# A change to a kernel

A Trainium2 kernel in raw Bass. Each change is traced through the code before it is run; then its result is given, and at the end why.

## The inputs

From the reference program:

~~~python
kernel_name = 'mk_decoder_preln_d2_seqx_r8_05be36'
~~~

The reference program's inputs, by name, type and shape:

~~~text
x: float32 [16, 64, 256]
ctx_1024: float32 [16, 64, 128]
mask_BxS2_bf1: bool [16, 64]
L0_attn_W_in: float32 [1280, 256]
L0_attn_W_dt: float32 [512, 128]
L0_attn_b_dt: float32 [512]
L0_attn_conv_w: float32 [512, 1, 4]
L0_attn_conv_b: float32 [512]
L0_attn_A_log: float32 [512, 16]
L0_attn_D_param: float32 [512]
L0_attn_W_out: float32 [256, 512]
L0_xattn_Wq: float32 [256, 2048]
L0_xattn_Wk: float32 [128, 2048]
L0_xattn_Wv: float32 [128, 2048]
L0_xattn_Wo: float32 [2048, 256]
L0_xattn_gq: float32 [128]
L0_xattn_gk: float32 [128]
L0_ffn_w_router: float32 [2, 256]
L0_ffn_w_fc: float32 [2, 1024, 256]
L0_ffn_w_proj: float32 [2, 256, 1024]
L1_attn_Wqkv: float32 [768, 256]
L1_attn_b_qkv: float32 [768]
L1_attn_Wout: float32 [256, 256]
L1_attn_b_out: float32 [256]
L1_xattn_Wq: float32 [256, 2048]
L1_xattn_Wk: float32 [128, 1024]
L1_xattn_Wv: float32 [128, 1024]
L1_xattn_Wo: float32 [2048, 256]
L1_ffn_w_gate: float32 [1024, 256]
L1_ffn_w_up: float32 [1024, 256]
L1_ffn_w_down: float32 [256, 1024]
~~~

## The kernel

This version passes the check below. Parts that the changes do not touch are left out, as marked.

~~~python
from contextlib import ExitStack
import concourse.bass as bass
from concourse import mybir
F32 = mybir.dt.float32
BF16 = mybir.dt.bfloat16
U8 = mybir.dt.uint8
ALU = mybir.AluOpType
ACT = mybir.ActivationFunctionType
AX = mybir.AxisListType
B, S, D = 16, 64, 256
TOK = B * S
NT = TOK // 128
KH = D // 128
HALF = TOK // 2
EPS = 1e-5
DI, DXB, DST, DCONV, DTR = 512, 64, 16, 4, 128
NK = DI // 128
CD, HD, NH = 128, 128, 16
NKV = 8
HID = 1024
HB = HID // 128
HDS = D // NH
M_X, M_B, M_C, M_DT = DI, 2 * DI, 2 * DI + DXB, 3 * DI + DXB
M_COLS = M_DT + DTR
MAGIC = 1.5 * 2.0 ** 23
NEG = -1e30
QSCALE = float(HD) ** -0.5
LOG1P_SPLIT = 2.0 ** -8
class Counted:
    def __init__(self, sem):
        self.sem, self.n = sem, 0
    def on(self, ins):
        ins.then_inc(self.sem, 1)
        self.n += 1
        return ins
def work_turns(order):
    seen, turns = {"act": 0, "dve": 0}, {}
    for w, (job, by) in enumerate(order):
        seen[by] += 1
        turns[job] = (w, by, seen[by])
    return turns
def program(nc, io, out):
    ctx = ExitStack()
    with ctx:
        def sb(name, shape, dt=F32):
            return ctx.enter_context(nc.sbuf_tensor(name, shape, dt))
        sems = {}
        def sem(name):
            if name not in sems:
                sems[name] = ctx.enter_context(nc.semaphore(name))
            return sems[name]
# ... lines 52 to 63 left out
        small = sb("small", [128, 160])
        head_mask = sb("head_mask", [128, 8])
        a_log = sb("a_log", [128, NK, DST])
        mpar = sb("mpar", [128, NK, 8])
        qkb = sb("qkb", [128, 4])
        ps = ctx.enter_context(nc.psum_tensor("ps", [128, 8, 512], F32))
        region = {"A": sb("region_a", [128, 48 * 256]), "B": sb("region_b", [128, 48 * 256]),
                  "C": sb("region_c", [128, 64 * 256])}
        m_rows = [nc.dram_tensor(f"m_rows{k}", (128, TOK), F32).ap() for k in range(NK)]
        def view(name, kb, shape, dt=F32, rows=128):
            size = 4 if dt == F32 else 2 if dt == BF16 else 1
            n = 1
            for d in shape:
                n *= d
            a = int(kb * 256)
            words = n * size // 4
            v = region[name][0:rows, a:a + words]
            if dt != F32:
                v = v.bitcast(dt)
            if len(shape) == 2:
                v = v.rearrange("p (a b) -> p a b", b=shape[1])
            if len(shape) == 3:
                v = v.rearrange("p (a b c) -> p a b c", b=shape[1], c=shape[2])
            return v
        eps_col = small[:, 0:1]
        one_col = small[:, 1:2]
        gq_col, gk_col, g_col = small[:, 3:4], small[:, 4:5], small[:, 5:6]
        m_win = view("B", 0, [KH, M_COLS])
        m_wdt = view("B", 14, [DI])
        m_wout = view("B", 16, [NK, D])
        m_sb = view("B", 20, [2, TOK], BF16, 96)
        m_rowsT = [view("B", 24 + 4 * i, [TOK]) for i in range(2)]
        m_cb = [view("B", 32, [TOK]), view("B", 36, [TOK]), view("C", 12, [TOK])]
        m_part = [view("B", 40 + 2 * i, [TOK], BF16) for i in range(3)]
        m_rest, m_dtl, m_e, m_ln, m_dtx, m_acc = [view("A", 4 * i, [TOK]) for i in range(6)]
        m_da = [view("C", 4 * i, [B, S]) for i in range(2)]
        m_h = [view("C", kb, [TOK]) for kb in (8, 16, 20)]
        m_hc = [view("C", 24 + 4 * i, [TOK]) for i in range(2)]
        m_u = view("C", 32, [NK, TOK])
        m_delta = [view("C", 48 + 4 * i, [B, S]) for i in range(2)]
        m_du = view("C", 56, [TOK])
        m_zs = view("C", 60, [TOK])
# ... lines 106 to 161 left out
        def tiles2(a):
            return ps[:, a, :].rearrange("p (t n) -> p t n", t=2)
        def pair(a):
            return ps[:, a:a + 2, :].rearrange("p a n -> p (a n)")
        def spread(col8):
            return col8.unsqueeze(2).to_broadcast([128, NT, S])
        def proj_no(what, k):
            if what == "low rank":
                return 1
            if what == "B":
                return 2
            if k == 0 and what != "z":
                return {"u": 3, "C": 4, "dt": 5}[what]
            if what == "z":
                return 9 + 4 * k if k < NK - 1 else 6 + 4 * k
            return 5 + 4 * (k - 1) + {"dt": 1, "u": 2, "C": 3}[what]
        PROJ_PAIR = {"u": 4, "C": 6, "dt": 0}
        def proj_pair(what, k):
            return PROJ_PAIR[what] if k == 0 and what != "z" else 6
        def head_order(layer):
            order = [(("wvo", i, 0), "dve") for i in range(NH // 2)]
            if layer == 1:
                order += [(("wqk", i, 0), "act") for i in range(NH // 2)]
            for i in range(NH // 2 + 1):
                if i < NH // 2:
                    for a in range(2):
                        order += [(("q", 2 * i + a, c), "act") for c in range(2)]
                        if layer == 0:
                            order += [(("k", 2 * i + a, c), "act") for c in range(2)]
                            order += [(("ss", 2 * i + a, c), "act") for c in range(2)]
                            order += [(("qn", 2 * i + a, 0), "act")]
                if i >= 1:
                    order += [(("pT", i - 1, a), "dve") for a in range(2)]
                    order += [(("o", i - 1, n), "act") for n in range(4)]
            return order
        TURNS = [work_turns(head_order(0)), work_turns(head_order(1))]
        block = ctx.enter_context(nc.Block())
        @block.sync
        def _(sp):
            def load(dst, src, name):
                sp.dma_start(dst, src).then_inc(sem(name), 16)
            for g in range(4):
                load(x[:, 2 * g:2 * g + 2, :], io["x"][:, 2 * g:2 * g + 2, :], f"ld_rows{g}")
            for k in range(KH):
                load(m_win[:, k, :], io["m_win"][:, k, :], "ld_m")
            for dst, name in ((ident, "ident"), (ones, "ones"), (identb, "identb"), (sel_b, "sel_b"),
                              (a_log, "a_log"), (mpar, "mpar"), (head_mask, "head_mask")):
                load(dst[:], io[name], "ld_const")
            load(small[:, 3:5], io["g"], "ld_const")
            load(qkb[:, :], io["a_bqk"], "ld_const")
            load(m_wdt, io["m_wdt"], "ld_m")
            load(m_wout, io["m_wout"], "ld_m")
            load(wvT, io["x0_wvT"], "ld_x0")
            load(wo, io["x0_wo"], "ld_x0")
            load(ctxT[:, :], io["ctxT"], "ld_x0")
            load(ctxn[:, :, :], io["ctxn"], "ld_x0")
            def store_rows(k):
                sp.wait_ge(sem("m_cT"), k + 1)
                sp.dma_start(m_rows[k], m_rowsT[k % 2]).then_inc(sem("st_rows"), 16)
            sp.wait_ge(sem("m_parts"), 1)
            for part in range(3):
                for a in range(2):
                    load(m_sb[32 * part:32 * part + 32, a, :], m_part[part][32 * a:32 * a + 32, :], "ld_sb")
            store_rows(0)
            for u in range(NK * DST):
                k, n = u // DST, u % DST
                if n == 0:
                    sp.wait_ge(sem("st_rows"), 16 * (k + 1))
                if n == DST - 3 and k < NK - 1:
                    store_rows(k + 1)
                if u >= 3:
                    sp.wait_ge(sem("m_hc"), u - 2)
                load(m_cb[u % 3], m_rows[k][8 * n:8 * n + 8].partition_broadcast(DST), f"ld_cb{u % 3}")
            sp.wait_ge(sem("m_delta"), NK)
            sp.wait_ge(sem("m_u"), NK)
            load(wq, io["x0_wq"], "ld_x0")
            load(wk, io["x0_wk"], "ld_x0")
            sp.wait_ge(sem("ln_xn"), 2 * NT)
            for name, dst in (("f_router", f_router), ("f_fc", f_fc), ("f_proj", f_proj)):
                load(dst, io[name], "ld_f")
            load(a_wqkv, io["a_wqkv"], "ld_a")
            load(a_wout, io["a_wout"], "ld_a")
            sp.wait_ge(sem("ln_xn"), 3 * NT)
            load(a_bias, io["a_bias"], "ld_a")
            load(a_bv, io["a_bv"].partition_broadcast(128), "ld_a")
            load(a_bo, io["a_bo"].partition_broadcast(128), "ld_a")
            for name, dst in (("x1_wvT", wvT1), ("x1_wo", wo1), ("x1_wqT", wqT1), ("x1_wkT", wkT1)):
                load(dst, io[name], "ld_x1")
            sp.wait_ge(sem("ln_xn"), 4 * NT)
            for i, name in enumerate(("t_gate", "t_up", "t_down")):
                load(t_w[i], io[name], "ld_t")
            sp.wait_ge(sem("ln_xn"), 5 * NT)
            load(mask_u8, io["mask"].partition_broadcast(128), "ld_x1m")
            for t in range(NT):
                sp.wait_ge(sem("y_done"), t + 1)
                sp.dma_start(out[:, t, :], x[:, t, :]).then_inc(sem("st_out"), 16)
            sp.wait_ge(sem("st_out"), 16 * NT)
        @block.gpsimd
        def _(pool):
            step = Counted(sem("pool_step"))
            for u in range(NK * DST):
                pool.wait_ge(sem("m_scan"), u + 1)
                pool.wait_ge(sem(f"ld_cb{u % 3}"), 16 * (u // 3 + 1))
                if u >= 2:
                    pool.wait_ge(sem("m_y"), u - 1)
                pool.tensor_tensor(m_hc[u % 2], m_h[u % 3], m_cb[u % 3], ALU.mult).then_inc(sem("m_hc"), 1)
            for h in range(NH):
                pool.wait_ge(sem("a_qk"), 8)
                if h >= 2:
                    pool.wait_ge(sem("a_s"), h - 1)
                pool.tensor_scalar(a_qm[h % 2], a_q[:, h // 8, :], head_mask[:, h % 8:h % 8 + 1], None,
                                   ALU.mult).then_inc(sem("a_qm"), 1)
            pool.wait_ge(sem("t_ws"), 1)
            for i in range(3):
                step.on(pool.tensor_scalar(t_w[i], t_w[i], small[:, 19 + i:20 + i], 1.0, ALU.mult, ALU.min))
                pool.wait_ge(step.sem, step.n)
                step.on(pool.tensor_scalar(t_w[i], t_w[i], -1.0, MAGIC, ALU.max, ALU.add))
                pool.wait_ge(step.sem, step.n)
                pool.tensor_scalar(t_wq[i], t_w[i], MAGIC, None, ALU.subtract).then_inc(sem("t_wq"), 1)
        @block.scalar
        def _(act):
            step = Counted(sem("act_step"))
            def after(ins):
                step.on(ins)
                act.wait_ge(step.sem, step.n)
            def norm_rows(ln, transposed=True):
                for g in range(4):
                    act.wait_ge(sem("ln_var"), 4 * ln + g + 1)
                    r = rstd[:, 2 * g:2 * g + 2]
                    after(act.activation(r, mv[:, 2 * g:2 * g + 2, 1], ACT.Ln, bias=eps_col))
                    act.activation(r, r, ACT.Exp, scale=-0.5).then_inc(sem("ln_rstd"), 1)
                if transposed:
                    for g in range(4):
                        act.wait_ge(sem("ln_tr"), 4 * ln + g + 1)
                        act.activation(xnT[:, :, 256 * g:256 * g + 256], tiles2(g), ACT.Copy)\
                            .then_inc(sem("ln_T"), 1)
            def exp_tables():
                act.preload_act_table_set("natural_log_exp_and_others")
# ... lines 300 to 303 left out
            act.activation(a_log[:, :, :], a_log[:, :, :], ACT.Exp).then_inc(sem("m_aexp"), 1)
            def done(what, k):
                act.wait_ge(sem("m_proj"), proj_no(what, k))
                return pair(proj_pair(what, k))
            def part0(src, rows):
                act.activation(m_part[0][0:rows], src[0:rows], ACT.Copy).then_inc(sem("m_p0"), 1)
            def part1(rows):
                act.wait_ge(sem("m_r1"), 1)
                act.activation(m_part[1][0:rows], m_rest[0:rows], ACT.Copy).then_inc(sem("m_p1"), 1)
            def c_rows(k):
                src = done("C", k)
                if k >= 2:
                    act.wait_ge(sem("st_rows"), 16 * (k - 1))
                act.activation(m_rowsT[k % 2], src, ACT.Copy).then_inc(sem("m_cT"), 1)
            def step_in(k):
                src = done("dt", k)
                if k == 0:
                    act.wait_ge(sem("m_b2"), 1)
                else:
                    act.wait_ge(sem("m_delta"), k)
                act.activation(m_dtx, src, ACT.Identity, bias=mpar[:, k, 7:8])
                act.activation(m_e, src, ACT.Abs, bias=mpar[:, k, 7:8]).then_inc(sem("m_ax"), 1)
            def step_log(k):
                act.wait_ge(sem("m_ax"), k + 1)
                after(act.activation(m_e, m_e, ACT.Exp, scale=-1.0))
                act.activation(m_ln, m_e, ACT.Ln, bias=one_col).then_inc(sem("m_ln"), 1)
            def channels(k):
                act.wait_ge(sem("m_conv"), k + 1)
                act.activation(m_u[:, k, :], m_acc, ACT.Silu, bias=mpar[:, k, 4:5]).then_inc(sem("m_u"), 1)
            act.wait_ge(sem("m_proj"), 1)
            act.activation(m_dtl, pair(0), ACT.Copy).then_inc(sem("m_dtl"), 1)
            act.wait_ge(sem("m_proj"), 2)
            part0(pair(2), 64)
            c_rows(0)
            part1(64)
            step_in(0)
            step_log(0)
            channels(0)
            exp_tables()
            for u in range(NK * DST):
                k, n = u // DST, u % DST
                if n == 0:
                    act.wait_ge(sem("m_delta"), k + 1)
                if u >= 2:
                    act.wait_ge(sem("m_scan"), u - 1)
                act.activation(m_da[n % 2][:, :, 1:S], m_delta[k % 2][:, :, 1:S], ACT.Exp,
                               scale=a_log[:, k, n:n + 1]).then_inc(sem("m_da"), 1)
                if k < NK - 1:
                    if n == 2:
                        step_in(k + 1)
                    if n == 3:
                        step_log(k + 1)
                    if n == 10:
                        c_rows(k + 1)
                    if n == DST - 1:
                        channels(k + 1)
                if n == DST - 1:
                    z = done("z", k)
                    act.wait_ge(sem("m_yg"), k)
                    if k < NK - 1:
                        act.wait_ge(sem("m_delta"), k + 2)
                    act.activation(m_zs, z, ACT.Silu).then_inc(sem("m_zs"), 1)
                    exp_tables()
            def cross(layer):
                turns, tag = TURNS[layer], f"x{layer}"
                filled, freed = sem(tag + "_filled"), sem(tag + "_free_act")
                def bank(job):
                    w = turns[job][0]
                    act.wait_ge(filled, w + 1)
                    return ps[:, 6 + w % 2, :]
# ... lines 374 to 378 left out
                def exps(i):
                    act.wait_ge(sem(tag + "_shift"), i + 1)
                    act.activation(sm_e, sm_t, ACT.Exp).then_inc(sem(tag + "_exp"), 1)
# ... lines 382 to 391 left out
                def keys(h):
                    if h >= 1:
                        act.wait_ge(sem("x0_kT"), 2 * h)
                    for c in range(2):
                        cs = slice(c * HALF, c * HALF + HALF)
                        b = bank(("k", h, c))
                        act.activation(k_sq[:, cs], b, ACT.Square)
                        act.activation(k_gain[:, cs], b, ACT.Copy, scale=g_col).then_inc(freed, 1)
# ... lines 400 to 468 left out
            for t in range(NT + 1):
# ... lines 470 to 476 left out
                if t >= 1:
                    act.wait_ge(sem("t_htr"), t)
                    act.activation(t_hqT, ps[:, 4, :].bitcast(BF16).rearrange("p (k n) -> p k n", k=HB),
                                   ACT.Copy).then_inc(sem("t_hT"), 1)
        @block.tensor
        def _(pe):
            def norm_rows(ln):
                for g in range(4):
                    pe.wait_ge(sem("ln_xn"), 8 * ln + 2 * g + 2)
                    for k in range(KH):
                        for a in range(2):
                            last = pe.transpose(tiles2(g)[:, k, 128 * a:128 * a + 128],
                                                xn[:, 2 * g + a, 128 * k:128 * k + 128], ident[:, :])
                    last.then_inc(sem("ln_tr"), 1)
                pe.wait_ge(sem("ln_T"), 4 * ln + 4)
            pe.wait_ge(sem("ld_const"), 144)
            norm_rows(0)
            pe.wait_ge(sem("ld_m"), 64)
            def project(pair_at, lhs, rows=128, rhs=None, halves=KH, cs=(0, 1)):
                for c in cs:
                    for k in range(halves):
                        last = pe.matmul(ps[0:rows, pair_at + c, :], lhs(k),
                                         (rhs if rhs is not None else xnT[:, k, :])[:, c * HALF:c * HALF + HALF],
                                         start=(k == 0), stop=(k == halves - 1))
                if cs[-1] == 1:
                    last.then_inc(sem("m_proj"), 1)
            def steps(k):
                project(proj_pair("dt", k), lambda _: m_wdt[:, 128 * k:128 * k + 128], 128, m_dtl, 1)
            def columns(what, k, cs=(0, 1)):
                a = {"u": M_X, "C": M_C, "z": 0}[what] + 128 * k
                project(proj_pair(what, k), lambda kh: m_win[:, kh, a:a + 128], cs=cs)
            project(0, lambda k: m_win[:, k, M_DT:M_COLS])
            project(2, lambda k: m_win[:, k, M_B:M_C], 64)
            columns("u", 0)
            columns("C", 0)
            pe.wait_ge(sem("m_dtl"), 1)
            steps(0)
            def put_b(u):
                if u == 0:
                    pe.wait_ge(sem("m_ax"), 1)
                    pe.wait_ge(sem("ld_sb"), 96)
                else:
                    pe.wait_ge(sem("m_dbu"), u)
                for c in range(2):
                    last = pe.matmul(ps[:, c, :], sel_b[:, u % 32, :], m_sb[:, u // 32, c * HALF:c * HALF + HALF],
                                     start=True, stop=True)
                last.then_inc(sem("m_b"), 1)
            def add_state(u):
                k, n = u // DST, u % DST
                pe.wait_ge(sem("m_hc"), u + 1)
                if u == 0:
                    pe.wait_ge(sem("m_conv"), 1)
                elif n == 0:
                    pe.wait_ge(sem("m_yd"), k)
                for c in range(2):
                    last = pe.matmul(ps[:, 4 + c, :], ident[:, :], m_hc[n % 2][:, c * HALF:c * HALF + HALF],
                                     start=(n == 0), stop=(n == DST - 1))
                last.then_inc(sem("m_y"), 1)
            put_b(0)
            for u in range(NK * DST):
# ... lines 537 to 541 left out
                if k < NK - 1:
                    if n == 1:
                        if k == 0:
                            pe.wait_ge(sem("m_cT"), 1)
                        else:
                            pe.wait_ge(sem("m_zs"), k)
                        steps(k + 1)
                    if n in (3, 4):
                        pe.wait_ge(sem("m_ax"), k + 2)
                        columns("u", k + 1, (n - 3,))
                    if n in (7, 9):
                        pe.wait_ge(sem("m_conv"), k + 2)
                        columns("C", k + 1, ((n - 7) // 2,))
                if n in (12, 14):
                    if k < NK - 1:
                        pe.wait_ge(sem("m_cT"), k + 2)
                    else:
                        pe.wait_ge(sem("m_zs"), k)
                    columns("z", k, ((n - 12) // 2,))
            add_state(NK * DST - 1)
            pe.wait_ge(sem("m_yg"), NK)
            for t in range(NT):
                for k in range(NK):
                    last = pe.matmul(tiles2(t // 2)[:, t % 2, :], m_u[:, k, 128 * t:128 * t + 128], m_wout[:, k, :],
                                     start=(k == 0), stop=(k == NK - 1))
                last.then_inc(sem("m_out"), 1)
            def cross(layer):
                turns, tag = TURNS[layer], f"x{layer}"
                by_turn = {w: (by, n) for w, by, n in turns.values()}
                pe.wait_ge(sem("ld_" + tag), 96 if layer == 0 else 64)
                def bank(job):
                    w = turns[job][0]
                    if w >= 2:
                        by, n = by_turn[w - 2]
                        pe.wait_ge(sem(f"{tag}_free_{by}"), n)
                    return ps[:, 6 + w % 2, :]
# ... lines 578 to 595 left out
                def queries(h):
                    for c in range(2):
                        b = bank(("q", h, c))
                        for k in range(KH):
                            w = wq[:, k, HD * h:HD * h + HD] if layer == 0 else wqk[:, h, k, :]
                            last = pe.matmul(b, w, xnT[:, k, c * HALF:c * HALF + HALF],
                                             start=(k == 0), stop=(k == KH - 1))
                        last.then_inc(filled, 1)
                def keys(h):
                    for c in range(2):
                        b = bank(("k", h, c))
                        pe.matmul(b, wk[:, HD * h:HD * h + HD], ctxT[:, c * HALF:c * HALF + HALF],
                                  start=True, stop=True).then_inc(filled, 1)
# ... lines 609 to 638 left out
                def turn_probs(i):
                    pe.wait_ge(sem(tag + "_p"), i + 1)
                    for a in range(2):
                        b = bank(("pT", i, a))
                        for m in range(4):
                            c = 8 * a + 2 * m
                            last = pe.transpose(b[:, 128 * m:128 * m + 128],
                                                sm_t[:, c:c + 2, :].rearrange("p a b -> p (a b)"), ident[:, :])
                        last.then_inc(filled, 1)
# ... lines 648 to 829 left out
        def _(dve):
            step = Counted(sem("dve_step"))
            def after(ins):
                step.on(ins)
                dve.wait_ge(step.sem, step.n)
            def norm_rows(ln, ready=None):
                def scale(g):
                    dve.wait_ge(sem("ln_rstd"), 4 * ln + g + 1)
                    for t in (2 * g, 2 * g + 1):
                        dve.tensor_scalar(xn[:, t, :], x[:, t, :], mv[:, t, 0:1], rstd[:, t:t + 1],
                                          ALU.subtract, ALU.mult).then_inc(sem("ln_xn"), 1)
                for g in range(4):
                    if ln == 0:
                        dve.wait_ge(sem(f"ld_rows{g}"), 16)
                    if ready is not None:
                        dve.wait_ge(ready[0], ready[1][g])
                        after(dve.tensor_tensor(x[:, 2 * g:2 * g + 2, :], tiles2(g), x[:, 2 * g:2 * g + 2, :],
                                                ALU.add))
                    for t in (2 * g, 2 * g + 1):
                        last = dve.bn_stats(stats[:, t, :], x[:, t, :])
                    after(last)
                    for t in (2 * g, 2 * g + 1):
                        last = dve.bn_aggr(mv[:, t, :], stats[:, t, :])
                    last.then_inc(sem("ln_var"), 1)
                    if g >= 1:
                        scale(g - 1)
                scale(3)
            dve.memset(eps_col, EPS)
            dve.memset(one_col, 1.0).then_inc(sem("ready"), 1)
            norm_rows(0)
            for i in range(2):
                after(dve.memset(m_da[i][:, :, 0:1], 0.0))
            dve.wait_ge(sem("ld_const"), 144)
            dve.tensor_scalar(mpar[:, :, 7:8], mpar[:, :, 6:7], 2.0, None, ALU.mult).then_inc(sem("m_b2"), 1)
            dve.wait_ge(sem("m_aexp"), 1)
            after(dve.tensor_scalar(a_log[:, :, :], a_log[:, :, :], -1.0, None, ALU.mult))
            def done(what, k):
                dve.wait_ge(sem("m_proj"), proj_no(what, k))
                return pair(proj_pair(what, k))
            def rest_of(src, rows):
                dve.wait_ge(sem("m_p0"), 1)
                dve.tensor_tensor(m_rest[0:rows], src[0:rows], m_part[0][0:rows], ALU.subtract)\
                    .then_inc(sem("m_r1"), 1)
            def last_part(rows):
                dve.wait_ge(sem("m_r1"), 1)
                dve.wait_ge(sem("m_p1"), 1)
                dve.tensor_tensor(m_part[2][0:rows], m_rest[0:rows], m_part[1][0:rows], ALU.subtract)\
                    .then_inc(sem("m_parts"), 1)
            def convolve(k):
                src = done("u", k)
                raw = src.rearrange("p (b t) -> p b t", t=S)
                acc = m_acc.rearrange("p (b t) -> p b t", t=S)
                if k:
                    dve.wait_ge(sem("m_u"), k)
                after(dve.tensor_scalar(m_acc, src, mpar[:, k, DCONV - 1:DCONV], None, ALU.mult))
                for lag in range(1, DCONV):
                    ins = dve.scalar_tensor_tensor(out=acc[:, :, lag:], in0=raw[:, :, :S - lag],
                                                   scalar=mpar[:, k, DCONV - 1 - lag:DCONV - lag],
                                                   in1=acc[:, :, lag:], op0=ALU.mult, op1=ALU.add)
                    if lag < DCONV - 1:
                        after(ins)
                ins.then_inc(sem("m_conv"), 1)
            def softplus(k):
                dve.wait_ge(sem("m_ln"), k + 1)
                poly, below = m_zs, m_rest
                after(dve.tensor_scalar(poly, m_e, 1.0 / 3.0, -0.5, ALU.mult, ALU.add))
                after(dve.tensor_tensor(poly, poly, m_e, ALU.mult))
                after(dve.scalar_tensor_tensor(out=poly, in0=poly, scalar=1.0, in1=m_e, op0=ALU.add, op1=ALU.mult))
                after(dve.tensor_scalar(below, m_e, LOG1P_SPLIT, None, ALU.is_lt))
                after(dve.copy_predicated(m_ln, below.bitcast(mybir.dt.uint32), poly))
                if k >= 2:
                    dve.wait_ge(sem("m_da"), DST * (k - 1))
                dve.scalar_tensor_tensor(out=m_delta[k % 2].rearrange("p b t -> p (b t)"), in0=m_dtx, scalar=0.0,
                                         in1=m_ln, op0=ALU.max, op1=ALU.add).then_inc(sem("m_delta"), 1)
            def finish_block(k):
                dve.wait_ge(sem("m_y"), DST * (k + 1))
                dve.scalar_tensor_tensor(out=m_u[:, k, :], in0=m_u[:, k, :], scalar=mpar[:, k, 5:6], in1=pair(4),
                                         op0=ALU.mult, op1=ALU.add).then_inc(sem("m_yd"), 1)
                dve.wait_ge(sem("m_yd"), k + 1)
                dve.wait_ge(sem("m_zs"), k + 1)
                dve.tensor_tensor(m_u[:, k, :], m_u[:, k, :], m_zs, ALU.mult).then_inc(sem("m_yg"), 1)
            rest_of(pair(2), 64)
            last_part(64)
            convolve(0)
            softplus(0)
            for u in range(NK * DST):
                k, n = u // DST, u % DST
                if n == 0:
                    dve.wait_ge(sem("m_u"), k + 1)
                    dve.wait_ge(sem("m_delta"), k + 1)
                    after(dve.tensor_tensor(m_du, m_delta[k % 2].rearrange("p b t -> p (b t)"), m_u[:, k, :],
                                            ALU.mult))
                dve.wait_ge(sem("m_b"), u + 1)
                if u >= 1:
                    dve.wait_ge(sem("m_scan"), u)
                dve.tensor_tensor(pair(2), pair(0), m_du, ALU.mult).then_inc(sem("m_dbu"), 1)
                dve.wait_ge(sem("m_dbu"), u + 1)
                dve.wait_ge(sem("m_da"), u + 1)
                if u >= 3:
                    dve.wait_ge(sem("m_hc"), u - 2)
                dve.tensor_tensor_scan(m_h[u % 3], m_da[n % 2].rearrange("p b t -> p (b t)"), pair(2), 0.0,
                                       ALU.mult, ALU.add).then_inc(sem("m_scan"), 1)
                if n == 1 and k:
                    finish_block(k - 1)
                if k < NK - 1:
                    if n == 5:
                        convolve(k + 1)
                    if n == 7:
                        softplus(k + 1)
            finish_block(NK - 1)
            def cross(layer):
                turns, tag = TURNS[layer], f"x{layer}"
                filled, freed = sem(tag + "_filled"), sem(tag + "_free_dve")
                def bank(job):
                    w = turns[job][0]
                    dve.wait_ge(filled, w + 1)
                    return ps[:, 6 + w % 2, :]
                for i in range(NH // 2):
                    b = bank(("wvo", i, 0))
                    dve.tensor_copy(wvo[:, 2 * i:2 * i + 2, :], b.rearrange("p (a n) -> p a n", a=2)).then_inc(freed, 1)
                top, den = small[:, 128:144], small[:, 144:160]
                def over_keys(col16):
                    return col16.unsqueeze(2).to_broadcast([128, B, S])
                def shift(i):
                    s = pair(4).rearrange("p (a b) -> p a b", b=S)
                    dve.wait_ge(sem(tag + "_s"), i + 1)
                    if layer == 0:
                        dve.wait_ge(sem("x0_rq"), 2 * i + 2)
                        ins = dve.tensor_tensor(sm_t, s, over_keys(small[:, 112:128]), ALU.mult)
                    else:
                        ins = dve.scalar_tensor_tensor(out=sm_t, in0=s, scalar=QSCALE, in1=mask_add,
                                                       op0=ALU.mult, op1=ALU.add)
                    ins.then_inc(sem(tag + "_t"), 1)
                    dve.wait_ge(sem(tag + "_t"), i + 1)
                    after(dve.tensor_reduce(top, sm_t, AX.X, ALU.max))
                    dve.tensor_tensor(sm_t, sm_t, over_keys(top), ALU.subtract).then_inc(sem(tag + "_shift"), 1)
                def divide(i):
                    dve.wait_ge(sem(tag + "_exp"), i + 1)
                    if layer == 1:
                        after(dve.tensor_tensor(sm_e, sm_e, mask_f, ALU.mult))
                    after(dve.tensor_reduce(den, sm_e, AX.X, ALU.add))
                    if layer == 1:
                        after(dve.tensor_scalar(den, den, 1e-30, None, ALU.max))
                    after(dve.reciprocal(den, den))
                    dve.tensor_tensor(sm_t, sm_e, over_keys(den), ALU.mult).then_inc(sem(tag + "_p"), 1)
                for i in range(NH // 2 + 1):
                    if i >= 1:
                        shift(i - 1)
                        divide(i - 1)
                    if i < NH // 2 and layer == 0:
                        for a in range(2):
                            for c in range(2):
                                cs = slice(c * HALF, c * HALF + HALF)
                                dve.wait_ge(sem("x0_rk"), 2 * (2 * i + a) + c + 1)
                                dve.tensor_tensor(k_T[a][:, cs], k_gain[:, cs], k_rn[:, cs], ALU.mult)\
                                    .then_inc(sem("x0_kT"), 1)
                    if i >= 1:
                        for a in range(2):
                            dve.tensor_copy(p_T[:, a, :], bank(("pT", i - 1, a))).then_inc(freed, 1)
# ... lines 989 to 1038 left out
            def a_divide(h):
                dve.wait_ge(sem("a_exp"), h + 1)
                e, dens = a_e[h % 2], dens2[h % 2]
                after(dve.tensor_reduce(dens, e, AX.X, ALU.add))
                after(dve.reciprocal(dens, dens))
                dve.tensor_tensor(e, e, spread(dens), ALU.mult).then_inc(sem("a_p"), 1)
# ... lines 1045 to 1096 left out
            for t in range(NT + 1):
# ... lines 1098 to 1113 left out
                if t >= 1:
                    dve.wait_ge(sem("t_dn"), t)
                    dve.scalar_tensor_tensor(out=x[:, t - 1, :], in0=ps[:, 5 + (t - 1) % 2, 0:D],
                                             scalar=dn[:, t - 1:t], in1=x[:, t - 1, :],
                                             op0=ALU.mult, op1=ALU.add).then_inc(sem("y_done"), 1)
def layouts(i):
    import numpy as np
    def kparts(a):
        return a.reshape(-1, 128, a.shape[1]).transpose(1, 0, 2)
    def heads(a, n):
        return a.reshape(n, 128, a.shape[1]).transpose(1, 0, 2)
    w = i["L0_attn_W_in"]
    cut = np.cumsum([DI, DXB, DXB, DI])
    z, xb, bm, cm, dt = np.split(w, cut, axis=0)
    def grouped(a):
        return a.reshape((NK, 8, DST) + a.shape[1:]).swapaxes(1, 2).reshape(a.shape)
    cm = grouped(cm)
    z = grouped(z)
    xb = np.broadcast_to(xb.reshape(NK, 16, 1, D), (NK, 16, 8, D)).reshape(DI, D)
    win = np.concatenate([z, xb, bm, cm, dt], axis=0).T
    def chan(a):
        return grouped(a).reshape(NK, 128, -1).transpose(1, 0, 2)
    zero = np.zeros((DI, 1), np.float32)
    mpar = np.concatenate([i["L0_attn_conv_w"].reshape(DI, DCONV), i["L0_attn_conv_b"][:, None],
                           i["L0_attn_D_param"][:, None], i["L0_attn_b_dt"][:, None], zero], axis=1)
    ctx = i["ctx_1024"]
# ... lines 1140 to 1149 left out
    r = {
# ... lines 1151 to 1155 left out
        "head_mask": (np.arange(128)[:, None] // HDS == np.arange(8)[None, :]).astype(np.float32),
        "a_bias": a_bias.astype(np.float32),
        "m_win": kparts(win), "m_wdt": grouped(i["L0_attn_W_dt"]).T, "m_wout": kparts(grouped(i["L0_attn_W_out"].T)),
        "a_log": chan(i["L0_attn_A_log"]), "mpar": chan(mpar),
        "g": np.stack([i["L0_xattn_gq"], i["L0_xattn_gk"]], axis=1),
        "x0_wq": kparts(i["L0_xattn_Wq"]), "x0_wk": i["L0_xattn_Wk"],
        "x0_wvT": i["L0_xattn_Wv"].reshape(CD, NH, HD).transpose(2, 1, 0), "x0_wo": heads(i["L0_xattn_Wo"], NH),
# ... lines 1163 to 1174 left out
def kernel(**inputs):
# ... lines 1176 to 1179 left out
    arrays, io = {}, {}
    for name, a in layouts({k: np.asarray(v) for k, v in inputs.items()}).items():
        arrays[f"in_{name}"] = a
        io[name] = nc.dram_tensor(f"in_{name}", a.shape, mybir.dt.from_np(a.dtype), kind="ExternalInput").ap()
    out = nc.dram_tensor("out_x", (128, NT, D), F32, kind="ExternalOutput").ap()
# ... lines 1185 to 1188 left out
~~~

## The check

Each version is built for the chip and then run in the instruction-level simulator with its race detector on. The run must end, and the outputs must be finite and agree with the reference within bounds. A version can fail by a data race, a semaphore race, a deadlock, NaN or inf, wrong values, a read of memory that it has not written, or a refusal by the build. The simulator fills memory that was never written with NaN and refuses most reads of bytes that still belong to an earlier tile.

## Change 1, to the kernel above

~~~diff
--- before.py
+++ after.py
@@ -20,7 +20,7 @@
 HID = 1024
 HB = HID // 128
 HDS = D // NH
-M_X, M_B, M_C, M_DT = DI, 2 * DI, 2 * DI + DXB, 3 * DI + DXB
+M_X, M_B, M_C, M_DT = DI, DI + 2 * 128, DI + 2 * 128 + DXB, 2 * DI + 2 * 128 + DXB
 M_COLS = M_DT + DTR
 MAGIC = 1.5 * 2.0 ** 23
 NEG = -1e30
@@ -68,7 +68,7 @@
         qkb = sb("qkb", [128, 4])
         ps = ctx.enter_context(nc.psum_tensor("ps", [128, 8, 512], F32))
         region = {"A": sb("region_a", [128, 48 * 256]), "B": sb("region_b", [128, 48 * 256]),
-                  "C": sb("region_c", [128, 64 * 256])}
+                  "C": sb("region_c", [128, 64 * 256]), "D": sb("region_d", [128, 4 * 256])}
         m_rows = [nc.dram_tensor(f"m_rows{k}", (128, TOK), F32).ap() for k in range(NK)]
         def view(name, kb, shape, dt=F32, rows=128):
             size = 4 if dt == F32 else 2 if dt == BF16 else 1
@@ -87,6 +87,7 @@
             return v
         eps_col = small[:, 0:1]
         one_col = small[:, 1:2]
+        half_col, thr_col = small[:, 6:7], small[:, 7:8]
         gq_col, gk_col, g_col = small[:, 3:4], small[:, 4:5], small[:, 5:6]
         m_win = view("B", 0, [KH, M_COLS])
         m_wdt = view("B", 14, [DI])
@@ -95,7 +96,10 @@
         m_rowsT = [view("B", 24 + 4 * i, [TOK]) for i in range(2)]
         m_cb = [view("B", 32, [TOK]), view("B", 36, [TOK]), view("C", 12, [TOK])]
         m_part = [view("B", 40 + 2 * i, [TOK], BF16) for i in range(3)]
-        m_rest, m_dtl, m_e, m_ln, m_dtx, m_acc = [view("A", 4 * i, [TOK]) for i in range(6)]
+        m_rest, m_dtl, m_e, m_ln, m_pos, m_acc = [view("A", 4 * i, [TOK]) for i in range(6)]
+        m_below, m_sq, m_poly = m_rest, view("B", 40, [TOK]), view("B", 44, [TOK])
+        m_wconv = view("B", 12, [NK, 128])
+        m_xs = view("D", 0, [B, S])
         m_da = [view("C", 4 * i, [B, S]) for i in range(2)]
         m_h = [view("C", kb, [TOK]) for kb in (8, 16, 20)]
         m_hc = [view("C", 24 + 4 * i, [TOK]) for i in range(2)]
@@ -165,17 +169,14 @@
             return ps[:, a:a + 2, :].rearrange("p a n -> p (a n)")
         def spread(col8):
             return col8.unsqueeze(2).to_broadcast([128, NT, S])
+        PROJ_ORDER = [("low rank", 0), ("B", 0), ("x", 0), ("C", 0), ("dt", 0), ("conv", 0)]
+        for k in range(NK):
+            if k < NK - 1:
+                PROJ_ORDER += [("dt", k + 1), ("C", k + 1)] + [("x", 1)] * (k == 1) + [("conv", k + 1)]
+            PROJ_ORDER += [("z", k)]
         def proj_no(what, k):
-            if what == "low rank":
-                return 1
-            if what == "B":
-                return 2
-            if k == 0 and what != "z":
-                return {"u": 3, "C": 4, "dt": 5}[what]
-            if what == "z":
-                return 9 + 4 * k if k < NK - 1 else 6 + 4 * k
-            return 5 + 4 * (k - 1) + {"dt": 1, "u": 2, "C": 3}[what]
-        PROJ_PAIR = {"u": 4, "C": 6, "dt": 0}
+            return PROJ_ORDER.index((what, k)) + 1
+        PROJ_PAIR = {"x": 4, "C": 6, "dt": 0, "conv": 4}
         def proj_pair(what, k):
             return PROJ_PAIR[what] if k == 0 and what != "z" else 6
         def head_order(layer):
@@ -210,6 +211,7 @@
             load(small[:, 3:5], io["g"], "ld_const")
             load(qkb[:, :], io["a_bqk"], "ld_const")
             load(m_wdt, io["m_wdt"], "ld_m")
+            load(m_wconv, io["m_wconv"], "ld_m")
             load(m_wout, io["m_wout"], "ld_m")
             load(wvT, io["x0_wvT"], "ld_x0")
             load(wo, io["x0_wo"], "ld_x0")
@@ -259,12 +261,34 @@
         @block.gpsimd
         def _(pool):
             step = Counted(sem("pool_step"))
+            def softplus_poly(k):
+                pool.wait_ge(sem("m_sq"), k)
+                pool.tensor_tensor(m_poly, m_poly, m_sq, ALU.mult).then_inc(sem("m_pa"), 1)
+                pool.wait_ge(sem("m_pa"), k)
+                pool.tensor_tensor(m_poly, m_poly, m_e, ALU.add).then_inc(sem("m_pb"), 1)
+            def softplus_sum(k):
+                pool.wait_ge(sem("m_sel"), k)
+                if k >= 2:
+                    pool.wait_ge(sem("m_da"), DST * (k - 1))
+                pool.tensor_tensor(m_delta[k % 2].rearrange("p b t -> p (b t)"), m_pos, m_ln, ALU.add)\
+                    .then_inc(sem("m_delta"), 1)
+            def gate(k):
+                pool.wait_ge(sem("m_yd"), k + 1)
+                pool.wait_ge(sem("m_zs"), k + 1)
+                pool.tensor_tensor(m_u[:, k, :], m_u[:, k, :], m_zs, ALU.mult).then_inc(sem("m_yg"), 1)
             for u in range(NK * DST):
+                k, n = u // DST, u % DST
                 pool.wait_ge(sem("m_scan"), u + 1)
                 pool.wait_ge(sem(f"ld_cb{u % 3}"), 16 * (u // 3 + 1))
                 if u >= 2:
                     pool.wait_ge(sem("m_y"), u - 1)
                 pool.tensor_tensor(m_hc[u % 2], m_h[u % 3], m_cb[u % 3], ALU.mult).then_inc(sem("m_hc"), 1)
+                if n == 4 and k >= 1:
+                    gate(k - 1)
+                if n == 8 and k < NK - 1:
+                    softplus_poly(k + 1)
+                if n == 13 and k < NK - 1:
+                    softplus_sum(k + 1)
             for h in range(NH):
                 pool.wait_ge(sem("a_qk"), 8)
                 if h >= 2:
@@ -317,27 +341,44 @@
                 act.activation(m_rowsT[k % 2], src, ACT.Copy).then_inc(sem("m_cT"), 1)
             def step_in(k):
                 src = done("dt", k)
-                if k == 0:
-                    act.wait_ge(sem("m_b2"), 1)
-                else:
+                act.wait_ge(sem("m_b2"), 1)
+                if k >= 1:
                     act.wait_ge(sem("m_delta"), k)
-                act.activation(m_dtx, src, ACT.Identity, bias=mpar[:, k, 7:8])
+                act.activation(m_pos, src, ACT.Relu, bias=mpar[:, k, 7:8])
                 act.activation(m_e, src, ACT.Abs, bias=mpar[:, k, 7:8]).then_inc(sem("m_ax"), 1)
             def step_log(k):
                 act.wait_ge(sem("m_ax"), k + 1)
                 after(act.activation(m_e, m_e, ACT.Exp, scale=-1.0))
                 act.activation(m_ln, m_e, ACT.Ln, bias=one_col).then_inc(sem("m_ln"), 1)
+            def step_poly(k):
+                act.activation(m_poly, m_e, ACT.Identity, scale=1.0 / 3.0, bias=half_col)
+                act.activation(m_sq, m_e, ACT.Square).then_inc(sem("m_sq"), 1)
+            def step_below(k):
+                act.activation(m_below, m_e, ACT.Relu, scale=-1.0, bias=thr_col).then_inc(sem("m_below"), 1)
+            def lags(q):
+                src = done("x", q).rearrange("p (b t) -> p b t", t=S)
+                if q:
+                    act.wait_ge(sem("m_conv"), 2)
+                for lag in range(DCONV):
+                    rows = slice(32 * lag, 32 * lag + 32)
+                    last = act.activation(m_xs[rows, :, lag:], src[rows, :, :S - lag], ACT.Copy)
+                last.then_inc(sem("m_xs"), 1)
+            def convolved(k):
+                act.activation(m_acc, done("conv", k), ACT.Identity, bias=mpar[:, k, 4:5]).then_inc(sem("m_conv"), 1)
             def channels(k):
                 act.wait_ge(sem("m_conv"), k + 1)
-                act.activation(m_u[:, k, :], m_acc, ACT.Silu, bias=mpar[:, k, 4:5]).then_inc(sem("m_u"), 1)
+                act.activation(m_u[:, k, :], m_acc, ACT.Silu).then_inc(sem("m_u"), 1)
             act.wait_ge(sem("m_proj"), 1)
             act.activation(m_dtl, pair(0), ACT.Copy).then_inc(sem("m_dtl"), 1)
             act.wait_ge(sem("m_proj"), 2)
             part0(pair(2), 64)
+            act.wait_ge(sem("m_pad"), 1)
+            lags(0)
             c_rows(0)
             part1(64)
             step_in(0)
             step_log(0)
+            convolved(0)
             channels(0)
             exp_tables()
             for u in range(NK * DST):
@@ -353,8 +394,16 @@
                         step_in(k + 1)
                     if n == 3:
                         step_log(k + 1)
-                    if n == 10:
+                    if n == 4:
+                        step_poly(k + 1)
+                    if n == 5:
+                        step_below(k + 1)
+                    if n == 8:
                         c_rows(k + 1)
+                    if n == 10 and k == 1:
+                        lags(1)
+                    if n == 12:
+                        convolved(k + 1)
                     if n == DST - 1:
                         channels(k + 1)
                 if n == DST - 1:
@@ -491,7 +540,7 @@
                 pe.wait_ge(sem("ln_T"), 4 * ln + 4)
             pe.wait_ge(sem("ld_const"), 144)
             norm_rows(0)
-            pe.wait_ge(sem("ld_m"), 64)
+            pe.wait_ge(sem("ld_m"), 80)
             def project(pair_at, lhs, rows=128, rhs=None, halves=KH, cs=(0, 1)):
                 for c in cs:
                     for k in range(halves):
@@ -503,14 +552,19 @@
             def steps(k):
                 project(proj_pair("dt", k), lambda _: m_wdt[:, 128 * k:128 * k + 128], 128, m_dtl, 1)
             def columns(what, k, cs=(0, 1)):
-                a = {"u": M_X, "C": M_C, "z": 0}[what] + 128 * k
+                a = {"x": M_X, "C": M_C, "z": 0}[what] + 128 * k
                 project(proj_pair(what, k), lambda kh: m_win[:, kh, a:a + 128], cs=cs)
+            def convolve(k, cs=(0, 1)):
+                pe.wait_ge(sem("m_xs"), k // 2 + 1)
+                project(proj_pair("conv", k), lambda _: m_wconv[:, k, :], 128, m_xs.rearrange("p b t -> p (b t)"), 1,
+                        cs)
             project(0, lambda k: m_win[:, k, M_DT:M_COLS])
             project(2, lambda k: m_win[:, k, M_B:M_C], 64)
-            columns("u", 0)
+            columns("x", 0)
             columns("C", 0)
             pe.wait_ge(sem("m_dtl"), 1)
             steps(0)
+            convolve(0)
             def put_b(u):
                 if u == 0:
                     pe.wait_ge(sem("m_ax"), 1)
@@ -546,20 +600,25 @@
                         else:
                             pe.wait_ge(sem("m_zs"), k)
                         steps(k + 1)
-                    if n in (3, 4):
+                    if n in (4, 5):
                         pe.wait_ge(sem("m_ax"), k + 2)
-                        columns("u", k + 1, (n - 3,))
-                    if n in (7, 9):
+                        columns("C", k + 1, (n - 4,))
+                    if n in (8, 9) and k == 1:
+                        pe.wait_ge(sem("m_cT"), 3)
+                        columns("x", 1, (n - 8,))
+                    if n == 11:
+                        if k != 1:
+                            pe.wait_ge(sem("m_cT"), k + 2)
+                        convolve(k + 1)
+                if n in (13, 14):
+                    if k < NK - 1:
                         pe.wait_ge(sem("m_conv"), k + 2)
-                        columns("C", k + 1, ((n - 7) // 2,))
-                if n in (12, 14):
-                    if k < NK - 1:
-                        pe.wait_ge(sem("m_cT"), k + 2)
                     else:
                         pe.wait_ge(sem("m_zs"), k)
-                    columns("z", k, ((n - 12) // 2,))
+                    columns("z", k, (n - 13,))
             add_state(NK * DST - 1)
-            pe.wait_ge(sem("m_yg"), NK)
+            pe.wait_ge(sem("m_yg"), NK - 1)
+            pe.wait_ge(sem("m_yg_last"), 1)
             for t in range(NT):
                 for k in range(NK):
                     last = pe.matmul(tiles2(t // 2)[:, t % 2, :], m_u[:, k, 128 * t:128 * t + 128], m_wout[:, k, :],
@@ -855,17 +914,17 @@
                         scale(g - 1)
                 scale(3)
             dve.memset(eps_col, EPS)
+            dve.memset(half_col, -0.5)
+            dve.memset(thr_col, LOG1P_SPLIT)
             dve.memset(one_col, 1.0).then_inc(sem("ready"), 1)
             norm_rows(0)
             for i in range(2):
                 after(dve.memset(m_da[i][:, :, 0:1], 0.0))
+            dve.memset(m_xs[:, :, 0:DCONV - 1], 0.0).then_inc(sem("m_pad"), 1)
             dve.wait_ge(sem("ld_const"), 144)
             dve.tensor_scalar(mpar[:, :, 7:8], mpar[:, :, 6:7], 2.0, None, ALU.mult).then_inc(sem("m_b2"), 1)
             dve.wait_ge(sem("m_aexp"), 1)
             after(dve.tensor_scalar(a_log[:, :, :], a_log[:, :, :], -1.0, None, ALU.mult))
-            def done(what, k):
-                dve.wait_ge(sem("m_proj"), proj_no(what, k))
-                return pair(proj_pair(what, k))
             def rest_of(src, rows):
                 dve.wait_ge(sem("m_p0"), 1)
                 dve.tensor_tensor(m_rest[0:rows], src[0:rows], m_part[0][0:rows], ALU.subtract)\
@@ -875,43 +934,28 @@
                 dve.wait_ge(sem("m_p1"), 1)
                 dve.tensor_tensor(m_part[2][0:rows], m_rest[0:rows], m_part[1][0:rows], ALU.subtract)\
                     .then_inc(sem("m_parts"), 1)
-            def convolve(k):
-                src = done("u", k)
-                raw = src.rearrange("p (b t) -> p b t", t=S)
-                acc = m_acc.rearrange("p (b t) -> p b t", t=S)
-                if k:
-                    dve.wait_ge(sem("m_u"), k)
-                after(dve.tensor_scalar(m_acc, src, mpar[:, k, DCONV - 1:DCONV], None, ALU.mult))
-                for lag in range(1, DCONV):
-                    ins = dve.scalar_tensor_tensor(out=acc[:, :, lag:], in0=raw[:, :, :S - lag],
-                                                   scalar=mpar[:, k, DCONV - 1 - lag:DCONV - lag],
-                                                   in1=acc[:, :, lag:], op0=ALU.mult, op1=ALU.add)
-                    if lag < DCONV - 1:
-                        after(ins)
-                ins.then_inc(sem("m_conv"), 1)
-            def softplus(k):
-                dve.wait_ge(sem("m_ln"), k + 1)
-                poly, below = m_zs, m_rest
+            def first_step():
+                dve.wait_ge(sem("m_ln"), 1)
+                poly = m_zs
                 after(dve.tensor_scalar(poly, m_e, 1.0 / 3.0, -0.5, ALU.mult, ALU.add))
                 after(dve.tensor_tensor(poly, poly, m_e, ALU.mult))
                 after(dve.scalar_tensor_tensor(out=poly, in0=poly, scalar=1.0, in1=m_e, op0=ALU.add, op1=ALU.mult))
-                after(dve.tensor_scalar(below, m_e, LOG1P_SPLIT, None, ALU.is_lt))
-                after(dve.copy_predicated(m_ln, below.bitcast(mybir.dt.uint32), poly))
-                if k >= 2:
-                    dve.wait_ge(sem("m_da"), DST * (k - 1))
-                dve.scalar_tensor_tensor(out=m_delta[k % 2].rearrange("p b t -> p (b t)"), in0=m_dtx, scalar=0.0,
-                                         in1=m_ln, op0=ALU.max, op1=ALU.add).then_inc(sem("m_delta"), 1)
-            def finish_block(k):
+                after(dve.tensor_scalar(m_below, m_e, LOG1P_SPLIT, None, ALU.is_lt))
+                after(dve.copy_predicated(m_ln, m_below.bitcast(mybir.dt.uint32), poly))
+                dve.tensor_tensor(m_delta[0].rearrange("p b t -> p (b t)"), m_pos, m_ln, ALU.add)\
+                    .then_inc(sem("m_delta"), 1)
+            def select_log(k):
+                dve.wait_ge(sem("m_ln"), k + 1)
+                dve.wait_ge(sem("m_below"), k)
+                dve.wait_ge(sem("m_pb"), k)
+                dve.copy_predicated(m_ln, m_below.bitcast(mybir.dt.uint32), m_poly).then_inc(sem("m_sel"), 1)
+            def skip(k):
                 dve.wait_ge(sem("m_y"), DST * (k + 1))
                 dve.scalar_tensor_tensor(out=m_u[:, k, :], in0=m_u[:, k, :], scalar=mpar[:, k, 5:6], in1=pair(4),
                                          op0=ALU.mult, op1=ALU.add).then_inc(sem("m_yd"), 1)
-                dve.wait_ge(sem("m_yd"), k + 1)
-                dve.wait_ge(sem("m_zs"), k + 1)
-                dve.tensor_tensor(m_u[:, k, :], m_u[:, k, :], m_zs, ALU.mult).then_inc(sem("m_yg"), 1)
             rest_of(pair(2), 64)
             last_part(64)
-            convolve(0)
-            softplus(0)
+            first_step()
             for u in range(NK * DST):
                 k, n = u // DST, u % DST
                 if n == 0:
@@ -930,13 +974,13 @@
                 dve.tensor_tensor_scan(m_h[u % 3], m_da[n % 2].rearrange("p b t -> p (b t)"), pair(2), 0.0,
                                        ALU.mult, ALU.add).then_inc(sem("m_scan"), 1)
                 if n == 1 and k:
-                    finish_block(k - 1)
-                if k < NK - 1:
-                    if n == 5:
-                        convolve(k + 1)
-                    if n == 7:
-                        softplus(k + 1)
-            finish_block(NK - 1)
+                    skip(k - 1)
+                if n == 12 and k < NK - 1:
+                    select_log(k + 1)
+            skip(NK - 1)
+            dve.wait_ge(sem("m_yd"), NK)
+            dve.wait_ge(sem("m_zs"), NK)
+            dve.tensor_tensor(m_u[:, NK - 1, :], m_u[:, NK - 1, :], m_zs, ALU.mult).then_inc(sem("m_yg_last"), 1)
             def cross(layer):
                 turns, tag = TURNS[layer], f"x{layer}"
                 filled, freed = sem(tag + "_filled"), sem(tag + "_free_dve")
@@ -1129,10 +1173,16 @@
         return a.reshape((NK, 8, DST) + a.shape[1:]).swapaxes(1, 2).reshape(a.shape)
     cm = grouped(cm)
     z = grouped(z)
-    xb = np.broadcast_to(xb.reshape(NK, 16, 1, D), (NK, 16, 8, D)).reshape(DI, D)
+    xb = np.broadcast_to(xb.reshape(2, 1, 32, D), (2, DCONV, 32, D)).reshape(2 * 128, D)
     win = np.concatenate([z, xb, bm, cm, dt], axis=0).T
     def chan(a):
         return grouped(a).reshape(NK, 128, -1).transpose(1, 0, 2)
+    conv_w = grouped(i["L0_attn_conv_w"].reshape(DI, DCONV)).reshape(NK, DST, 8, DCONV)
+    wconv = np.zeros((DCONV, 2, DST, NK, DST, 8), np.float32)
+    for lag in range(DCONV):
+        for k in range(NK):
+            for c in range(DST):
+                wconv[lag, k % 2, c, k, c, :] = conv_w[k, c, :, DCONV - 1 - lag]
     zero = np.zeros((DI, 1), np.float32)
     mpar = np.concatenate([i["L0_attn_conv_w"].reshape(DI, DCONV), i["L0_attn_conv_b"][:, None],
                            i["L0_attn_D_param"][:, None], i["L0_attn_b_dt"][:, None], zero], axis=1)
@@ -1156,6 +1206,7 @@
         "head_mask": (np.arange(128)[:, None] // HDS == np.arange(8)[None, :]).astype(np.float32),
         "a_bias": a_bias.astype(np.float32),
         "m_win": kparts(win), "m_wdt": grouped(i["L0_attn_W_dt"]).T, "m_wout": kparts(grouped(i["L0_attn_W_out"].T)),
+        "m_wconv": wconv.reshape(128, NK, 128),
         "a_log": chan(i["L0_attn_A_log"]), "mpar": chan(mpar),
         "g": np.stack([i["L0_xattn_gq"], i["L0_xattn_gk"]], axis=1),
         "x0_wq": kparts(i["L0_xattn_Wq"]), "x0_wk": i["L0_xattn_Wk"],
~~~

### Trace

1. The hunks in order.
   - Column constants: `M_B`, `M_C`, `M_DT` shrink, because x takes 256 columns.
   - Region D (4 KiB) is added, with `m_xs` in it. `half_col`/`thr_col` take `small` 6 and 7. `m_pos` replaces `m_dtx`. `m_below` = `m_rest`, `m_sq` = B 40, `m_poly` = B 44, `m_wconv` = B 12.
   - `PROJ_ORDER` replaces the arithmetic.
   - SP makes one more `ld_m` load.
   - Pool gains the softplus polynomial, the sum and the gate (`m_pa`, `m_pb`, `m_delta`, `m_yg`).
   - ACT gains `lags`, `convolved`, `step_poly` and `step_below`, and `c_rows` moves to n=8.
   - PE gains `convolve` and moves the projections.
   - DVE loses the convolution, most of softplus and all gates but the last, and its remaining work is split into functions such as `select_log` and `skip`.
   - The host layouts gain `m_wconv` and a new `xb`.

2. Column widths. z is 512 wide, x is 2*4*32=256, B is 64, C is 512. So M_B=768, M_C=832, M_DT=1344 and M_COLS=1472, which is the concatenation order in `win`. `m_win` takes 2*1472*4 = 11776 bytes, below 12 KiB. `m_wconv` takes 4*128*4 = 2 KiB and fills B 12..14, up to `m_wdt` at 14. It does not overlap.

3. Do the weights compute the old convolution? Old partition 8c+j of block k held xb row 16k+c. New group q holds rows 32q..32q+31, once per lag at partition 32*lag+i. Block k uses q=k//2 and i=16*(k%2)+c, which is `wconv[lag, k % 2, c, k, c, :]`. Row group `lag` holds x[t-lag], weighted by tap 3-lag, as before. `grouped` gives (NK, 16, 8, 4), so the vector has length 8. The bias moves into `convolved`. The values match.

4. Are all bytes of `m_xs` written? DVE zeroes columns 0..2 on all rows and increments `m_pad`. ACT waits for it, then writes columns lag..63 on rows 32*lag..+32. The starts 0, 32, 64, 96 are quadrant starts. The union covers all 64 columns, so no NaN meets a zero weight. `lags(1)` rewrites the same columns, and the zeros stay.

5. Projection counts. PE issues low rank 1, B 2, x0 3, C0 4, dt0 5, conv0 6. Block 0 gives dt1 7, C1 8, conv1 9, z0 10. Block 1 gives dt2 11, C2 12, x1 13, conv2 14, z1 15. Block 2 gives 16 to 19 and z3 is 20. PE trips n=1, (4,5), (8,9), 11, (13,14) follow that order, and only the half with c=1 increments. The index function agrees.

6. PSUM banks 4 and 5. x0 is written, then `lags(0)` reads it and increments `m_xs`. `convolve(0)` waits `m_xs` ≥ 1 and overwrites. `convolved(0)` waits `m_proj` 6, and `add_state(0)` waits `m_conv` 1. Later blocks wait `m_yd`, raised by `skip`, the reader. No two engines meet there.

7. PSUM banks 6 and 7.
   - Block 0: `steps(1)` waits `m_cT` 1, C1 waits `m_ax` 2, conv1 waits `m_cT` 2, z0 waits `m_conv` 2.
   - Block 1: dt2 waits `m_zs` 1, C2 `m_ax` 3, x1 `m_cT` 3. conv2 skips `m_cT` but waits `m_xs` 2, which `lags(1)` raises after reading x1. z1 waits `m_conv` 3.
   - Block 3: z3 waits `m_zs` 3.
   Each overwrite waits on its reader.

8. Can `lags(1)` overwrite `m_xs` while PE still reads it for conv1? `act.wait_ge(sem("m_conv"), 2)` follows `convolved(1)`, which waited for `m_proj` 9, the end of conv1. Closed. `convolve(3)` waits `m_xs` 2 and reads group 1, as it should.

9. Softplus on ACT, Pool and DVE for k=1. `step_in(1)` waits `m_delta` 1 and writes `m_pos` and `m_e`. `step_log` waits on its Exp before Ln. `step_poly` writes e/3-0.5 and e², then increments `m_sq`; ACT is strict FIFO. Pool multiplies, waits `m_pa` 1, adds `m_e`, and increments `m_pb`. The result e+e²(e/3-0.5) equals the old one. The mask is Relu(2^-8-e), nonzero bits exactly where e is below the split. `select_log` waits `m_ln` 2, `m_below` 1, `m_pb` 1, then `m_sel` 1 lets Pool sum. `m_pos` already carries the Relu.

10. Reuse for k=2. `step_in(2)` waits `m_delta` 2, raised after Pool read `m_pos` and `m_ln`. `m_sel` precedes that, so DVE has read `m_below` and `m_poly`. `m_pb` precedes `m_sel`, so Pool has read `m_e` and `m_sq`. `m_delta[0]` is rewritten only after `m_da` 16, and the DVE read for `m_du` precedes the scans Pool waited on. One wait covers all five buffers.

11. `m_sq` and `m_poly` lie over `m_part`. The DMAs that read `m_part` end in `ld_sb` 96, awaited in `put_b(0)`. ACT at u=4 waited `m_scan` 3, which follows `m_b`. `m_rest` was last read before DVE raised `m_delta` 1. Ordered.

12. Two engines increment `m_delta`: DVE once, Pool for k≥1. Pool's first increment waits on `m_sel` 1, later than DVE's own in DVE order, so value 1 has only one source. `m_yg` comes from Pool alone, with `m_yg_last` for DVE. PE's waits for 3 and 1 cover all four blocks. `m_zs` is rewritten after `m_yg` k.

13. Can the trips lock? ACT n=12 needs PE n=11, which needs ACT n=8 (`m_cT`) or n=10 (`m_xs`). ACT n=10 needs PE n=9, and PE n=8 needs ACT n=8, which needs C from PE n=5. DVE n=12 needs Pool n=8, which needs ACT n=4. Pool n=13 needs DVE n=12 and scan 13, whose `m_da` ACT issued first. ACT n=15 needs PE n=14, Pool n=13 and, through `m_yg`, Pool n=4. Every edge points to earlier work. The placement of `put_b`/`add_state` in lines 537 to 541 is left out but unchanged.

14. `ld_m`: two halves, `m_wdt`, `m_wconv`, `m_wout` make 5*16=80, the new wait. `c_rows` at n=8: `c_rows(3)` needs `st_rows` 32, and store 1 was issued at u=13. `m_acc` is written and read by ACT, with `m_conv` awaited between. The SP loads of `wq`/`wk` wait `m_delta` 4 and `m_u` 4, after every region A read of this phase.

15. Operands: Pool touches only SBUF, ACT reads PSUM and writes fp32 SBUF, and the matmul is fp32 [128,128] by [128,512]. `half_col` and `thr_col` are set before `ready`, and norm 0 orders ACT after them. The removed DVE `done` has no printed later use. Other users of `small` 6 and 7, and the full SBUF total with 4 KiB more, are in left-out lines.

16. Weighing: no printed line gives a fault. The riskiest new access is `lags(1)` rewriting `m_xs` under PE's reads, closed by `act.wait_ge(sem("m_conv"), 2)`. What remains is space and unseen views. The forecast is that this version will pass.

Verdict before the run: it passes the check (chance of passing: 84 in 100).

### Result

The version passed the check. It also gave the right result on a Trainium2 chip.

## Why change 1 passed

A near version deadlocked:

~~~text
DeadlockException: Deadlock detected!
simulate(): machine quiescent with 52 timeline(s) still parked — deadlock:
  core 0 I-112: parked on SemWait { wait: SyncWait { sync_type: semaphore, id: 114, ant_name: Some("m_hc"), wait_mode: sem_ge_imm, wait_value: Some(12), wait_reg: None }, receive_overhead_ns: 0 }
  core 0 I-2012: parked on SemWait { wait: SyncWait { sync_type: semaphore, id: 194, ant_name: Some("m_dbu"), wait_mode: sem_ge_imm, wait_value: Some(13), wait_reg: None }, receive_overhead_ns: 29 }
[cut]
~~~

From that version to this one:

~~~diff
--- before.py
+++ after.py
@@ -173,5 +173,5 @@
         for k in range(NK):
             if k < NK - 1:
-                PROJ_ORDER += [("dt", k + 1), ("C", k + 1)] + [("x", 1)] * (k == 0) + [("conv", k + 1)]
+                PROJ_ORDER += [("dt", k + 1), ("C", k + 1)] + [("x", 1)] * (k == 1) + [("conv", k + 1)]
             PROJ_ORDER += [("z", k)]
         def proj_no(what, k):
@@ -401,5 +401,5 @@
                     if n == 8:
                         c_rows(k + 1)
-                    if n == 10 and k == 0:
+                    if n == 10 and k == 1:
                         lags(1)
                     if n == 12:
@@ -604,9 +604,9 @@
                         pe.wait_ge(sem("m_ax"), k + 2)
                         columns("C", k + 1, (n - 4,))
-                    if n in (8, 9) and k == 0:
-                        pe.wait_ge(sem("m_cT"), 2)
+                    if n in (8, 9) and k == 1:
+                        pe.wait_ge(sem("m_cT"), 3)
                         columns("x", 1, (n - 8,))
                     if n == 11:
-                        if k >= 1:
+                        if k != 1:
                             pe.wait_ge(sem("m_cT"), k + 2)
                         convolve(k + 1)
~~~

The place most easily broken is the trip in which ACT runs `lags(1)`. That function holds `act.wait_ge(sem("m_conv"), 2)`, and only ACT raises `m_conv`: `convolved(0)` before the loop makes it 1, and `convolved(1)` at k=0, n=12 makes it 2. The guard `if n == 10 and k == 1:` puts the wait at u=26, after `convolved(1)` at u=12, so it is already met.

The near version had `if n == 10 and k == 0:`. ACT then waits at u=10 for an increment that it issues itself at u=12. Its last `m_da` increment is number 11. DVE at u=11 still raises `m_dbu` to 12, then waits for `m_da` 12. `m_scan` and `m_hc` therefore stop at 11. The message fits: the wait on `m_hc` 12 is likely SP before the `m_cb` load of u=14, and the wait on `m_dbu` 13 is likely PE in `put_b(13)`. The message does not name the engines, and the printed part does not show ACT's own wait.

The deciding rule comes from the code: one queue cannot pass a wait whose only increment stands later in that same queue. In the passing version PE's rereading of `m_xs` is also covered, since `done("x", 1)` waits for `m_proj` 13 and conv1 is number 9.

The trace in hindsight. The forecast was right. Step 8 came nearest: it quoted the `m_conv` wait and placed `convolved(1)` before it. Step 13, the lock check, followed ACT n=10 only to PE n=9 and never listed this wait as an edge, so the self-wait was not tested there.

Step 10 is false in "One wait covers all five buffers": it names six, `m_pos`, `m_ln`, `m_below`, `m_poly`, `m_e` and `m_sq`.

Step 13 rested on left-out lines for where `put_b` and `add_state` stand. Step 15 left open other uses of `small` 6 and 7 and the SBUF total; the build and the pass settle the space, and show no harm from the columns in this run.

To carry over. When a block that contains a semaphore wait is placed in a particular loop trip, check that the increment it needs does not stand later in the same engine's queue, and include that wait in the list of deadlock edges.
